# A change to a kernel

A Trainium2 kernel in raw Bass. Each change is traced through the code before it is run; then its result is given, and at the end why.

## The inputs

From the reference program:

~~~python
kernel_name = 'mk_prb_d1_jaxref_r4_0970cb'
_drawn_inputs = setup_inputs
def setup_inputs(seed: int=0):
    np.random.seed(seed)
    _w = jnp.asarray
    def _L0_attn_setup():
        import jax, jax.numpy as jnp
        import numpy as np
        B, L, D = (2, 512, 256)
        H, HD = (16, 64)
        LD = 64
        key = jax.random.key(seed)
        ks = jax.random.split(key, 6)
        s = lambda fan_in: 1.0 / np.sqrt(fan_in)
        x_bld = jax.random.normal(ks[0], (B, L, D), dtype=jnp.float32)
        Wq = jax.random.normal(ks[1], (D, H, HD), dtype=jnp.float32) * s(D)
        Wkv_down = jax.random.normal(ks[2], (D, LD), dtype=jnp.float32) * s(D)
        Wk_up = jax.random.normal(ks[3], (LD, H, HD), dtype=jnp.float32) * s(LD)
        Wv_up = jax.random.normal(ks[4], (LD, H, HD), dtype=jnp.float32) * s(LD)
        Wout = jax.random.normal(ks[5], (H, HD, D), dtype=jnp.float32) * s(H * HD)
        return {'x_bld': x_bld, 'Wq': Wq, 'Wkv_down': Wkv_down, 'Wk_up': Wk_up, 'Wv_up': Wv_up, 'Wout': Wout}
    _L0_attn_in = _L0_attn_setup()
    def _L0_ffn_setup():
        import jax, jax.numpy as jnp
        import numpy as np
        D_MODEL = 256
        key = jax.random.key(seed)
        k_x, k_w, k_a1, k_a2 = jax.random.split(key, 4)
        x = jax.random.normal(k_x, (4, 512, D_MODEL), dtype=jnp.float32)
        weight = jax.random.normal(k_w, (D_MODEL, D_MODEL), dtype=jnp.float32) * 0.02
        aux_weight1 = jax.random.normal(k_a1, (D_MODEL, D_MODEL), dtype=jnp.float32) * 0.02
        aux_weight2 = jax.random.normal(k_a2, (D_MODEL, D_MODEL), dtype=jnp.float32) * 0.02
        bias = jnp.zeros((D_MODEL,), dtype=jnp.float32)
        return {'x': x, 'weight': weight, 'aux_weight1': aux_weight1, 'aux_weight2': aux_weight2, 'bias': bias}
    _L0_ffn_in = _L0_ffn_setup()
    _d = {'L0_attn_x_bld': _L0_attn_in['x_bld'], 'L0_attn_Wq': _L0_attn_in['Wq'], 'L0_attn_Wkv_down': _L0_attn_in['Wkv_down'], 'L0_attn_Wk_up': _L0_attn_in['Wk_up'], 'L0_attn_Wv_up': _L0_attn_in['Wv_up'], 'L0_attn_Wout': _L0_attn_in['Wout'], 'L0_ffn_weight': _L0_ffn_in['weight'], 'L0_ffn_aux_weight1': _L0_ffn_in['aux_weight1'], 'L0_ffn_aux_weight2': _L0_ffn_in['aux_weight2'], 'L0_ffn_bias': _L0_ffn_in['bias']}
    _x0 = _d['L0_attn_x_bld']
    _d['L0_attn_x_bld'] = jax.random.normal(jax.random.fold_in(jax.random.key(seed), 1), (8, 1024, 256), dtype=_x0.dtype)
    del _x0
    return _d
def setup_inputs(seed=0):
    import zlib
    import numpy as np
    out = dict(_drawn_inputs(seed))
    spreads = {'L0_ffn_bias': (0.0, 0.1)}
    factors = {}
    for name, (base, spread) in spreads.items():
        noise = np.random.default_rng([zlib.crc32(name.encode()), seed]).standard_normal(out[name].shape)
        drawn = base * np.exp(spread * noise) if base else spread * noise
        out[name] = jnp.asarray(drawn.astype(out[name].dtype))
    for name, factor in factors.items():
        out[name] = (out[name] * factor).astype(out[name].dtype)
    return out
~~~

## The kernel

This version passes the check below. Parts that the changes do not touch are left out, as marked.

~~~python
# ... lines 1 to 3 stand in the diff
ALU = mybir.AluOpType
ACT = mybir.ActivationFunctionType
AX = mybir.AxisListType
F32 = mybir.dt.float32
F32R = mybir.dt.float32r
P = 128
BANK = 512
LATENT = 64
HEADS, HD = 16, 64
OCTET = 8
OCTETS = HEADS // OCTET
PAIRS = OCTET // 2
MAX_BANKS = 3
LOWEST = -3.0e38
EPS = 1e-5
SEGMENT_BLOCKS = [[3, 7, 4, 0], [5, 6, 2, 1]]
PLACE = {0: 0, 3: 1, 4: 2, 7: 3, 1: 0, 2: 1, 5: 2, 6: 3}
BLOCKS = 8
SEGMENTS = 2 * OCTETS
UNITS = 4 * SEGMENTS
# ... lines 24 to 31 stand in the diff
    return 0 if block in SEGMENT_BLOCKS[0] else 1
def octet_of(unit):
    return unit % UNITS // OCTET
def first_step(unit):
    n, r = divmod(unit, UNITS)
    return n * STEPS + sum(block_of(u) + 1 for u in range(r))
def key_block(unit, s):
    return block_of(unit) if s == 0 else s - 1
def max_chunks(unit):
# ... lines 41 to 127 stand in the diff
    for j in range(PAIRS):
        plan += two_parts("Q", (0, j)) + [("QL", (0, j))]
    maxima = [[("MAX", c) for c in max_chunks(u)] for u in range(AHEAD)]
    return (plan + [("W", "turn others")] + maxima[0] + [("W", "fold wvo"), ("MT", 0)] + maxima[1]
            + [("W", "fold wff"), ("MT", 1)])
P0_ITEMS = ("T", "K", "KN", "Q")
P1_ITEMS = ("MT", "R", "O", "F")
class Count:
    def __init__(self, plan):
        self.at = {}
        n = {}
        for kind, key in plan:
            group = "P0" if kind in P0_ITEMS else "P1" if kind in P1_ITEMS else kind
            for name in {group, kind}:
                self.at[name, kind, key] = n.get(name, 0)
                n[name] = n.get(name, 0) + 1
    def has(self, kind, key):
        return (kind, kind, key) in self.at
    def of(self, kind, key):
        return self.at[kind, kind, key]
    def p0(self, kind, key):
        return self.at["P0", kind, key]
    def p1(self, kind, key):
        return self.at["P1", kind, key]
# ... lines 152 to 160 stand in the diff
            return ctx.enter_context(nc.sbuf_tensor(name, shape, dt))
        names = []
        def sem(name):
            names.append(ctx.enter_context(nc.semaphore(name)))
# ... lines 165 to 167 left out
        k_hilo = [sb(f"k_hilo{i}", [P, L], F32R) for i in range(2)]
        k_ones = [sb(f"k_ones{i}", [LATENT + 1, L], F32R) for i in range(2)]
        latent = [sb(f"latent{i}", [P, BLOCKS, LATENT]) for i in range(2)]
# ... lines 171 to 177 stand in the diff
        y = sb("y", [P, Y_SLOTS, BANK])
        norm = sb("norm", [P, Y_SLOTS, BANK])
        wqk_hi = sb("wqk_hi", [P, C, HEADS * LATENT], F32R)
# ... lines 181 to 188 left out
        ident_f = sb("ident_f", [P, LATENT])
        ident2 = sb("ident2", [P, LATENT], F32R)
        ones = sb("ones", [P, LATENT])
# ... lines 192 to 203 stand in the diff
        max_bank = [ps[:, ST_BANKS + i, :] for i in range(MAX_BANKS)]
        y_bank, p1_bank = ps[:, 5, :], ps[:, 7, :]
        wq_banks = [ps[:, n, :] for n in (2, 3, 4, 7)]
# ... lines 207 to 218 left out
        xn_ready = sem("xn_ready")
        p0_full = sem("p0_full")
        p0_hi = sem("p0_hi")
        p0_free = sem("p0_free")
        q_twice = [sem(f"q_twice{j}") for j in range(PAIRS)]
        max_full = sem("max_full")
        max_free = sem("max_free")
# ... lines 226 to 232 left out
        y_copied = sem("y_copied")
        p1_full = sem("p1_full")
        p1_free = sem("p1_free")
        sums_gathered = [sem(f"sums_gathered{i}") for i in range(Y_SLOTS)]
        recip_done = sem("recip_done")
        recips_out = [sem(f"recips_out{i}") for i in range(Y_SLOTS)]
        recips_spread = [sem(f"recips_spread{i}") for i in range(Y_SLOTS)]
        y_normal = sem("y_normal")
        tanh_done = sem("tanh_done")
        ff_added = sem("ff_added")
# ... lines 243 to 245 left out
        wk_in, wv_in = p_sum[0:LATENT, 0, :], p_sum[0:LATENT, 1, :]
        acc_flat = acc[:, :, :].rearrange("p a n -> p (a n)")
        wkT = acc_flat[:, 0:512].rearrange("p (j n) -> p j n", n=LATENT)
# ... lines 249 to 255 stand in the diff
        aux1T = norm[:, 0, :].rearrange("p (c n) -> p c n", c=C)
        wkv_in = norm[:, 1, 0:C * LATENT].rearrange("p (c n) -> p c n", c=C)
        def x_blocks(xT, c, seg):
# ... lines 259 to 262 left out
        def load_all(sp):
            for dst, src, signal in (
# ... lines 265 to 270 left out
                (w_in, weight.rearrange("(c p) n -> p c n", p=P), others_loaded),
                (aux2_in, aux2.rearrange("(c p) n -> p c n", p=P), others_loaded),
                (bias_all[:, :], bias.rearrange("(a n) -> a n", a=1).broadcast_to([P, D]),
# ... lines 274 to 281 stand in the diff
            nc.gpsimd.memset(ident_f[:, :], 0.0).then_inc(consts_made, 1)
            nc.gpsimd.memset(causal[:, :], 0.0).then_inc(consts_made, 1)
            pool.wait_ge(consts_made, 3)
# ... lines 285 to 300 left out
        def fold_on_pe(pe, what, p0_uses):
            def square(bank, left, right):
                for c in range(C):
                    for k in range(C):
                        last = nc.tensor.matmul(ps[:, bank, c * D:(c + 1) * D],
# ... lines 306 to 418 left out
        def tensor_program(pe, plan, p0_banks):
# ... lines 420 to 428 left out
            def p0_ready():
                if n_p0 >= len(p0_banks):
                    pe.wait_ge(p0_free, n_p0 - len(p0_banks) + 1)
# ... lines 432 to 434 left out
            for kind, key in plan:
# ... lines 436 to 490 left out
                elif kind == "R":
# ... lines 492 to 494 left out
                    for g in range(2):
# ... lines 496 to 498 left out
                        last = nc.tensor.matmul(p1_bank[g * LATENT:(g + 1) * LATENT, :], ones[:, :],
# ... lines 500 to 502 left out
                elif kind in ("O0", "O"):
# ... lines 504 to 506 left out
                    for j in (0, 1) if kind == "O0" else (2, 3):
                        last = nc.tensor.matmul(p1_bank[:, 0:D], norm[:, key % Y_SLOTS, j * P:(j + 1) * P],
                                                wvo[:, octet_of(key) * PAIRS + j, :],
                                                start=(j == 0), stop=(j == PAIRS - 1))
                    if kind == "O":
                        last.then_inc(p1_full, 1)
                        n_p1 += 1
                elif kind == "F":
                    p1_ready()
                    tok = slice(key[1] * P, (key[1] + 1) * P)
                    three_passes(p1_bank[:, 0:D], lambda a, c: (xT_hi, xT_lo)[a][:, c, tok],
                                 lambda b, c: (wff_hi, wff_lo)[b][:, c, :]).then_inc(p1_full, 1)
                    n_p1 += 1
# ... lines 520 to 529 stand in the diff
                elif kind in ("K0", "K"):
                    if kind == "K0":
                        p0_ready()
                        pe.wait_ge(p0_free, count.p0("T", (key[0], 1, 1)) + 1)
                    tok = slice(key[1] * HALF, (key[1] + 1) * HALF)
                    last = three_passes(p0_bank, lambda a, c: (wkv_hi, wkv_lo)[a][:, c, :],
                                        lambda b, c: (xT_hi, xT_lo)[b][:, c, tok],
                                        chunks=[0 if kind == "K0" else 1])
                    if kind == "K":
                        last.then_inc(p0_full, 1)
                        n_p0 += 1
                elif kind == "KN":
                    p0_ready()
                    pe.wait_ge(p0_free, count.p0("K", (key, 1)) + 1)
                    for kb in range(BLOCKS):
                        last = nc.tensor.matmul(p0_bank[:, kb * LATENT:(kb + 1) * LATENT],
# ... lines 546 to 570 left out
        def scalar_program(act, plan, p0_banks):
# ... lines 572 to 575 left out
            for kind, key in plan:
# ... lines 577 to 599 left out
                elif kind == "MT":
                    act.wait_ge(p1_full, count.p1(kind, key) + 1)
# ... lines 602 to 604 left out
                    nc.scalar.activation(neg_rows[:, n % 4, :], p1_bank[0:OCTET, 0:P], ACT.Copy,
                                         scale=-1.0).then_inc(p1_free, 1)
                elif kind == "R":
                    act.wait_ge(p1_full, count.p1(kind, key) + 1)
                    if key >= Y_SLOTS:
                        act.wait_ge(p1_full, count.p1("O", key - Y_SLOTS) + 1)
                    nc.scalar.activation(norm[0:LATENT + 1, key % Y_SLOTS, :],
                                         p1_bank[0:LATENT + 1, :],
                                         ACT.Copy).then_inc(p1_free, 1)
# ... lines 614 to 620 stand in the diff
                elif kind == "LN2":
                    act.wait_ge(var_ready, count.of("LN1", key) + 1)
                    nc.scalar.activation(ln[:, 1, :], ln[:, 0, :], ACT.Sqrt).then_inc(sqrt_done, 1)
                elif kind in P0_ITEMS:
                    act.wait_ge(p0_full, count.p0(kind, key) + 1)
                    p0_bank = p0_banks[count.p0(kind, key) % len(p0_banks)]
                    if kind == "T":
                        b, c, half = key
                        nc.scalar.activation(xT_hi[:, c, half * HALF:(half + 1) * HALF], p0_bank,
                                             ACT.Copy).then_inc(p0_hi, 2)
                    elif kind == "K":
                        par, tok = key[0] % 2, slice(key[1] * HALF, (key[1] + 1) * HALF)
                        nc.scalar.activation(k_hilo[par][:, tok], p0_bank,
                                             ACT.Copy).then_inc(p0_hi, 1)
                        nc.scalar.activation(k_ones[par][0:LATENT, tok], p0_bank[0:LATENT, :],
                                             ACT.Copy).then_inc(p0_hi, 1)
                    elif kind == "KN":
# ... lines 638 to 643 stand in the diff
                        for g in range(2):
                            rows = slice(g * LATENT, (g + 1) * LATENT)
                            nc.scalar.activation(q_hi[seg % 2][rows, 2 * j + g, :],
                                                 p0_bank[rows, :], ACT.Copy).then_inc(p0_hi, 1)
        def vector_program(dve, plan, p0_banks):
            count = Count(plan)
            n_max = n_chain = 0
# ... lines 651 to 655 left out
            for kind, key in plan:
                if kind == "MAX":
                    unit, h, k0, w = key
                    dve.wait_ge(max_full, n_max + 1)
                    bank = max_bank[n_max % MAX_BANKS][:, 0:w]
                    if h == 0 and k0 == 0 and count.has("MT", unit - 4):
                        dve.wait_ge(p1_full, count.p1("MT", unit - 4) + 1)
                    if k0 + w == (block_of(unit) + 1) * P:
# ... lines 664 to 666 left out
                        ends = h == OCTET - 1
# ... lines 668 to 677 left out
                elif kind == "RC":
                    slot = key % Y_SLOTS
# ... lines 680 to 682 left out
                elif kind == "NM":
                    slot = key % Y_SLOTS
                    dve.wait_ge(recips_spread[slot], 32 * (key // Y_SLOTS + 1))
                    dve.wait_ge(y_copied, key + 1)
                    nc.vector.tensor_tensor(norm[:, slot, :], y[:, slot, :], norm[:, slot, :],
                                            ALU.mult).then_inc(y_normal, 1)
                elif kind == "O":
                    i = block_of(key)
                    dve.wait_ge(p1_full, count.p1(kind, key) + 1)
                    if octet_of(key) == 0:
                        dve.wait_ge(ff_added, count.of("FA", (key // UNITS, i)) + 1)
                    else:
                        dve.wait_ge(p1_free, count.p1("O", key - OCTET) + 1)
                    nc.vector.tensor_tensor(acc[:, i, :], acc[:, i, :], p1_bank[:, 0:D],
                                            ALU.add).then_inc(p1_free, 1)
                elif kind == "F":
# ... lines 699 to 705 stand in the diff
                    b, i = key
                    n = count.of("FA", key)
# ... lines 708 to 714 stand in the diff
                elif kind == "LN0":
                    b, k = key
                    dve.wait_ge(x_loaded, 16 * (count.of("LN1", b) + 1))
                    for i in (2 * k, 2 * k + 1):
                        last = nc.vector.bn_stats(stats[:, i, :], x_in[:, i, :])
                    chained(last)
                elif kind == "LN1":
                    for i in range(BLOCKS):
                        last = nc.vector.bn_aggr(mean_var[:, i, :], stats[:, i, :])
                    chained(last)
                    nc.vector.tensor_scalar(ln[:, 0, :], mean_var[:, :, 1], EPS, None,
                                            ALU.add).then_inc(var_ready, 1)
                elif kind == "LN3":
                    dve.wait_ge(sqrt_done, count.of("LN2", key) + 1)
# ... lines 729 to 732 left out
                                                    ALU.mult))
                    chained(nc.vector.tensor_scalar(ln[:, 3, :], ln[:, 4, :], -0.5, 1.5, ALU.mult,
                                                    ALU.add))
# ... lines 736 to 748 stand in the diff
                        b, c, half = key
                        tok = slice(half * HALF, (half + 1) * HALF)
                        nc.vector.tensor_tensor(xT_lo[:, c, tok], p0_bank,
                                                xT_hi[:, c, tok].bitcast(F32),
                                                ALU.subtract).then_inc(p0_free, 1)
                    elif kind == "KL":
                        par, tok = key[0] % 2, slice(key[1] * HALF, (key[1] + 1) * HALF)
# ... lines 756 to 763 stand in the diff
                            rows = slice(g * LATENT, (g + 1) * LATENT)
                            last = nc.vector.tensor_tensor(
                                q_lo[seg % 2][0:LATENT, 2 * j + g, :], p0_bank[rows, :],
                                q_hi[seg % 2][rows, 2 * j + g, :].bitcast(F32), ALU.subtract)
                        last.then_inc(p0_free, 1)
        def gpsimd_program(pool, plan):
            count = Count(plan)
            for kind, key in plan:
# ... lines 772 to 774 left out
                slot = t % PT_SLOTS
# ... lines 776 to 783 left out
                sums = p_sum[:, unit % SUM_SLOTS, part]
                if s == 1:
                    if g == 0 and unit >= SUM_SLOTS:
                        pool.wait_ge(p1_full, count.p1("R", unit - SUM_SLOTS) + 1)
                    other = probs[:, (t - 1) % PT_SLOTS, part]
                else:
                    other = sums
# ... lines 791 to 799 stand in the diff
                    seg, j = key
                    sp.wait_ge(p0_hi, 2 * count.p0(kind, key) + 2)
                    top, low = slice(0, LATENT), slice(LATENT, P)
# ... lines 803 to 807 left out
                elif kind == "MT":
                    n = count.of(kind, key)
                    sp.wait_ge(p1_free, count.p1(kind, key) + 1)
# ... lines 811 to 813 left out
                elif kind == "RG":
                    slot = key % Y_SLOTS
                    sp.wait_ge(p1_free, count.p1("R", key) + 1)
                    sp.dma_start(row_sums[:, slot, :], norm[0:P:LATENT, slot, :]
                                 ).then_inc(sums_gathered[slot], 16)
                elif kind == "RO":
                    slot = key % Y_SLOTS
                    sp.wait_ge(recip_done, count.of("RC", key) + 1)
                    sp.dma_start(recips[slot], row_sums[:, slot, :]).then_inc(recips_out[slot], 16)
                elif kind == "RB":
                    slot = key % Y_SLOTS
                    sp.wait_ge(recips_out[slot], 16 * (key // Y_SLOTS + 1))
                    for g in range(2):
                        row = recips[slot:slot + 1, g * PAIRS:(g + 1) * PAIRS, :]
                        sp.dma_start(norm[g * LATENT:(g + 1) * LATENT, slot, :],
                                     row.rearrange("a j q -> a (j q)").broadcast_to([LATENT, BANK])
                                     ).then_inc(recips_spread[slot], 16)
# ... lines 831 to 843 stand in the diff
            turned = sum(k == "MT" for k, _ in plan)
            for i in range(min(4, turned)):
                sp.wait_ge(row_placed[i], 16 * ((turned - i + 3) // 4))
            outputs = sum(k == "O" and octet_of(u) == 1 for k, u in plan)
# ... lines 848 to 854 stand in the diff
                    tensor_program(pe, plan, p0_banks)
                @block.scalar
                def _(act):
                    scalar_program(act, plan, p0_banks)
                @block.vector
                def _(dve):
                    vector_program(dve, plan, p0_banks)
                @block.gpsimd
                def _(pool):
                    if make_constants:
                        make_constants(pool)
                    gpsimd_program(pool, plan)
                @block.sync
# ... lines 868 to 879 stand in the diff
    import numpy as np
    import concourse.bacc as bacc
    from concourse.bass_utils import run_bass_kernel_spmd
    nc = bacc.Bacc("TRN2", target_bir_lowering=False, num_devices=1)
    arrays, args = {}, []
    for name in _INS:
        a = np.ascontiguousarray(inputs[name])
        arrays[f"in_{name}"] = a
        args.append(nc.dram_tensor(f"in_{name}", a.shape, F32, kind="ExternalInput").ap())
    shape = arrays["in_L0_attn_x_bld"].shape
    args.append(nc.dram_tensor("out_x", shape, F32, kind="ExternalOutput").ap())
# ... lines 891 to 893 left out
~~~

## The check

Each version is built for the chip and then run in the instruction-level simulator with its race detector on. The run must end, and the outputs must be finite and agree with the reference within bounds. A version can fail by a data race, a semaphore race, a deadlock, NaN or inf, wrong values, a read of memory that it has not written, or a refusal by the build. The simulator fills memory that was never written with NaN and refuses most reads of bytes that still belong to an earlier tile.

## Change 1, to the kernel above

~~~diff
--- before.py
+++ after.py
@@ -1,3 +1,4 @@
+import itertools
 from contextlib import ExitStack
 import concourse.bass as bass
 from concourse import mybir
@@ -24,8 +25,7 @@
 STEPS = OCTETS * BLOCKS * (BLOCKS + 1) // 2
 SEG_STEPS = STEPS // SEGMENTS
 AHEAD = 2
-LAG = 2
-ST_BANKS, PT_SLOTS, Y_SLOTS, SUM_SLOTS = 2, 4, 3, 3
+ST_BANKS, PT_SLOTS, Y_SLOTS, SUM_SLOTS = 2, 6, 3, 3
 def block_of(unit):
     return SEGMENT_BLOCKS[unit // 4 % 2][unit % 4]
 def segment_kind(block):
@@ -41,87 +41,337 @@
     keys = (block_of(unit) + 1) * P
     cuts = [(0, min(keys, BANK))] + ([(BANK, keys - BANK)] if keys > BANK else [])
     return [(unit, h, k0, w) for h in range(OCTET) for k0, w in cuts]
-OFF_PE = ("X", "QL", "TL", "KL", "FT", "FA", "RG", "RC", "RO", "RB", "NM", "LN0", "LN1", "LN2", "LN3",
-          "LN4")
+PE_TIME = {"ST": (462, 665), "PV": (846, 1070), "R": (846, 1070), "MT": (60, 330), "O0": (864, 1100),
+           "O": (864, 1100), "F": (708, 920), "T": (440, 660), "K0": (693, 900), "K": (693, 900),
+           "KN": (900, 1100), "Q0": (693, 900), "Q": (693, 900)}
+ACT_TIME = {"ST": (510, 650), "PV": (510, 650), "MT": (255, 310), "R": (510, 650),
+            "FT": (420, 470), "LN2": (4000, 1800), "T": (510, 650), "K": (1180, 1300),
+            "KN": (510, 650), "Q": (1230, 1300)}
+DVE_TIME = {"QL": (1300, 1400), "TL": (620, 720), "KL": (670, 770), "O": (350, 480),
+            "F": (340, 450), "FA": (700, 950), "RC": (850, 1000), "NM": (750, 900),
+            "LN0": (800, 900), "LN1": (1500, 1600), "LN3": (2000, 2200), "LN4": (700, 1300)}
+LANDING = {"Q": 2600, "MT": 2200, "X": 6000, "RG": 2200, "RO": 2200, "RB": 3200}
+NARROW = ("PV", "R")
+INTO_NARROW, OUT_OF_NARROW = 140, 180
+BATCH = 3
+SOON = 60
+class Order:
+    def __init__(self, batches):
+        self.batches, self.units = batches, batches * UNITS
+        self.steps = [(u, s) for u in range(self.units) for s in range(block_of(u) + 1)]
+        self.plan, self.later = [], []
+        self.free = dict.fromkeys(("PE", "ACT", "DVE", "POOL", "SP"), 0.0)
+        self.narrow = False
+        self.n_st = self.n_pv = self.n_max = self.n_p0 = self.n_f = 0
+        self.exp, self.masked, self.pv = [], [], []
+        self.rows = {u: 0.0 for u in range(AHEAD)}
+        self.max_free, self.max_end, self.turned = [], {}, set(range(AHEAD))
+        self.y_copied, self.normal, self.xn, self.turned_x = {-1: 0.0}, {}, {}, {}
+        self.q_ready = {(0, j): 0.0 for j in range(PAIRS)}
+        self.p0_free = self.p1_free = 0.0
+        self.open = {}
+        self.maxima = [c for u in range(AHEAD, self.units) for c in max_chunks(u)]
+        self.max_at = list(itertools.accumulate([c[3] / (OCTET * P) for c in self.maxima], initial=0))
+        self.turns, self.sums, self.outs = [], [], []
+        self.summed, self.out, self.added, self.kn = set(), set(), set(), {0}
+        self.p0 = [item for b in range(batches) for item in self.p0_items(b)]
+        self.f = [(b * STEPS + s * SEG_STEPS + 3 * k + 1, (b, i)) for b in range(batches)
+                  for s in range(2) for k, i in enumerate(SEGMENT_BLOCKS[s])]
+        self.x_at = [(b * STEPS + 2 * SEG_STEPS - 4, b + 1) for b in range(batches - 1)]
+    def p0_items(self, b):
+        at, out = b * STEPS, []
+        for s in range(SEGMENTS):
+            seg, more = b * SEGMENTS + s + 1, b + 1 < self.batches
+            t = at + s * SEG_STEPS
+            if s == SEGMENTS - 1 and more:
+                t -= 6
+                turns = [("T", (b + 1, c, half)) for half in range(2) for c in range(2)]
+                rest = [("K", (b + 1, 0)), ("K", (b + 1, 1)), ("KN", b + 1)]
+                out += [(t + 1.2 * n, *item) for n, item in enumerate(turns + rest)]
+                t += 9
+            if s < SEGMENTS - 1 or more:
+                out += [(t + (1.5 if s == SEGMENTS - 1 else 2) * j, "Q", (seg, j)) for j in range(PAIRS)]
+        return out
+    def run(self, engine, ready, times):
+        start = max(self.free[engine], ready)
+        self.free[engine] = start + times[0]
+        return start + times[1]
+    def on_pe(self, kind, ready, times=None):
+        takes, late = times or PE_TIME[kind]
+        narrow = kind in NARROW
+        turn = (INTO_NARROW if narrow else OUT_OF_NARROW) if narrow != self.narrow else 0
+        self.narrow = narrow
+        start = max(self.free["PE"], ready)
+        if ready > self.free["PE"]:
+            start += 90
+        self.free["PE"] = start + turn + takes
+        return start + turn + late
+    def after(self, when, kind, key):
+        self.later.append((when, kind, key))
+        self.later.sort(key=lambda item: item[0])
+    def flush(self):
+        while self.later and self.later[0][0] <= self.free["PE"] + 100:
+            when, kind, key = self.later.pop(0)
+            self.plan.append((kind, key))
+            if kind in ("QL", "TL", "KL"):
+                self.p0_free = self.run("DVE", when, DVE_TIME[kind])
+                if kind == "TL":
+                    self.turned_x[key] = self.p0_free
+            elif kind == "FT":
+                self.after(self.run("ACT", when, ACT_TIME[kind]), "FA", key)
+            elif kind == "FA":
+                self.run("DVE", when, DVE_TIME[kind])
+                self.added.add(key)
+            elif kind == "X":
+                end = self.run("SP", when, (150, LANDING[kind]))
+                for k in range(4):
+                    self.after(end + 1000 * k, "LN0", (key, k))
+            elif kind == "LN0":
+                end = self.run("DVE", when, DVE_TIME[kind])
+                if key[1] == 3:
+                    self.after(end, "LN1", key[0])
+            elif kind == "LN1":
+                self.after(self.run("DVE", when, DVE_TIME[kind]), "LN2", key)
+            elif kind == "LN2":
+                self.after(self.run("ACT", when, ACT_TIME[kind]), "LN3", key)
+            elif kind == "LN3":
+                end = self.run("DVE", when, DVE_TIME[kind])
+                for k in range(2):
+                    self.after(end + 1000 * k, "LN4", (key, k))
+            elif kind == "LN4":
+                self.xn[key] = self.run("DVE", when, DVE_TIME[kind])
+            elif kind in ("RG", "RO", "RB"):
+                end = self.run("SP", when, (150, LANDING[kind]))
+                self.after(end, {"RG": "RC", "RO": "RB", "RB": "NM"}[kind], key)
+            elif kind == "RC":
+                self.after(self.run("DVE", when, DVE_TIME[kind]), "RO", key)
+            elif kind == "NM":
+                self.normal[key] = self.run("DVE", when, DVE_TIME[kind])
+                self.outs.append((self.n_st / 2, key))
+    def choices(self):
+        out = []
+        now = self.n_st / 2
+        if self.n_st < 2 * len(self.steps):
+            t, g = divmod(self.n_st, 2)
+            u, s = self.steps[t]
+            old = t - PT_SLOTS
+            if u in self.rows and old < self.n_pv and self.slots_left(u, s, old):
+                ready = max(self.rows[u] if s == 0 else 0, self.exp[self.n_st - 2] if self.n_st > 1 else 0,
+                            max(self.pv[old], self.masked[2 * old + 1]) - 600 if old >= 0 else 0)
+                out.append((ready, None, self.place_st))
+        if self.n_max < len(self.maxima):
+            u, h, k0, w = self.maxima[self.n_max]
+            if u - 4 in self.turned or u < 4 + AHEAD:
+                q = self.q_ready.get((u // 4, h // 2))
+                if q is not None:
+                    bank = self.max_free[-MAX_BANKS] if self.n_max >= MAX_BANKS else 0
+                    out.append((max(q, bank), self.max_at[self.n_max], self.place_max))
+        if "P1" in self.open:
+            out.append((0, now - 0.5, self.place_p1_half))
+        else:
+            if self.turns:
+                out.append((max(self.max_end[self.turns[0]], self.p1_free), now - 9, self.place_mt))
+            if self.outs and self.block_added(self.outs[0][1]):
+                at, u = self.outs[0]
+                out.append((max(self.normal[u], self.p1_free), at, self.place_o))
+            if self.n_f < len(self.f):
+                at, (b, i) = self.f[self.n_f]
+                if b in self.kn:
+                    out.append((self.p1_free, at, self.place_f))
+        if "P0" in self.open:
+            out.append((0, now - 0.5, self.place_p0_half))
+        elif self.n_p0 < len(self.p0):
+            at, kind, key = self.p0[self.n_p0]
+            ready = self.p0_ready(kind, key)
+            if ready is not None:
+                out.append((max(ready, self.p0_free), at, self.place_p0))
+        return out
+    def block_added(self, u):
+        return (u // UNITS, block_of(u)) in self.added
+    def slots_left(self, u, s, old):
+        if old >= 0 and block_of(self.steps[old][0]) == 0 and self.steps[old][0] not in self.summed:
+            return False
+        return s == 0 or u < SUM_SLOTS or u - SUM_SLOTS in self.summed
+    def p0_ready(self, kind, key):
+        if kind == "T":
+            b, c, half = key
+            if self.n_f < 8 * b or (b, 2 * half + 1) not in self.xn:
+                return None
+            return self.xn[b, 2 * half + 1]
+        if kind == "K":
+            return self.turned_x.get((key[0], 1, 1))
+        if kind == "Q":
+            return 0 if self.n_st >= 2 * SEG_STEPS * (key[0] - 1) else None
+        return 0
+    def place_st(self, ready):
+        t, g = divmod(self.n_st, 2)
+        u, s = self.steps[t]
+        self.plan.append(("ST", (t, u, s, g)))
+        end = self.run("ACT", self.on_pe("ST", ready), ACT_TIME["ST"])
+        self.exp.append(end)
+        self.masked.append(self.run("POOL", end, (670, 720) if s == 0 else (1320, 1370)))
+        self.n_st += 1
+        if g == 1 and s == block_of(u):
+            self.sums.append((self.masked[-1], u))
+    def place_max(self, ready):
+        u, h, k0, w = self.maxima[self.n_max]
+        self.plan.append(("MAX", self.maxima[self.n_max]))
+        slot = max(0.42 * w + 16, 112)
+        end = self.on_pe("MAX", ready, (slot, 0.84 * w + 0))
+        whole = k0 + w == (block_of(u) + 1) * P
+        dve = (w + 80) / 0.96 if whole else 605
+        last = h == OCTET - 1 and whole
+        dve += 300 if last and k0 else 0
+        self.max_free.append(self.run("DVE", end, (dve, dve + (180 if whole else 130))))
+        self.n_max += 1
+        if last:
+            self.max_end[u] = self.max_free[-1]
+            self.turns.append(u)
+    def place_mt(self, ready):
+        u = self.turns.pop(0)
+        self.plan.append(("MT", u))
+        self.turned.add(u)
+        self.p1_free = self.run("ACT", self.on_pe("MT", ready), ACT_TIME["MT"])
+        self.rows[u] = self.run("SP", self.p1_free, (150, LANDING["MT"]))
+    def place_o(self, ready):
+        self.open["P1"] = self.outs.pop(0)[1]
+        self.plan.append(("O0", self.open["P1"]))
+        self.on_pe("O0", ready)
+    def place_p1_half(self, ready):
+        u = self.open.pop("P1")
+        self.plan.append(("O", u))
+        self.out.add(u)
+        self.p1_free = self.run("DVE", self.on_pe("O", ready), DVE_TIME["O"])
+    def place_f(self, ready):
+        key = self.f[self.n_f][1]
+        self.plan.append(("F", key))
+        self.n_f += 1
+        self.p1_free = self.run("DVE", self.on_pe("F", ready), DVE_TIME["F"])
+        self.after(self.p1_free, "FT", key)
+    def place_r(self, ready):
+        u = self.sums.pop(0)[1]
+        self.summed.add(u)
+        self.plan.append(("R", u))
+        self.p1_free = self.run("ACT", self.on_pe("R", ready), ACT_TIME["R"])
+        self.after(self.p1_free, "RG", u)
+    def place_p0(self, ready):
+        at, kind, key = self.p0[self.n_p0]
+        self.n_p0 += 1
+        if kind in ("Q", "K"):
+            self.plan.append((kind + "0", key))
+            self.on_pe(kind + "0", ready)
+            self.open["P0"] = (kind, key)
+            return
+        self.plan.append((kind, key))
+        end = self.run("ACT", self.on_pe(kind, ready), ACT_TIME[kind])
+        if kind == "KN":
+            self.kn.add(key)
+            self.p0_free = end + 100
+        else:
+            self.after(end, "TL", key)
+            self.p0_free = 1e12
+            b, c, half = key
+            if c == 1 and half == 0:
+                for k in range(2, 4):
+                    self.after(end + 1000 * (k - 2), "LN4", (b, k))
+    def place_p0_half(self, ready):
+        kind, key = self.open.pop("P0")
+        self.plan.append((kind, key))
+        end = self.run("ACT", self.on_pe(kind, ready), ACT_TIME[kind])
+        self.after(end, kind + "L", key)
+        self.p0_free = 1e12
+        if kind == "Q":
+            self.q_ready[key] = self.run("SP", end, (200, LANDING["Q"]))
+    def pv_ready(self, t):
+        u, s = self.steps[t]
+        if s:
+            return max(self.exp[2 * t: 2 * t + 2])
+        return max(*self.masked[2 * t: 2 * t + 2], self.y_copied.get(u - 1, 1e12))
+    def pv_batch(self):
+        n, at = 0, self.free["PE"] + INTO_NARROW
+        for t in range(self.n_pv, self.n_st // 2):
+            u, s = self.steps[t]
+            if self.pv_ready(t) > at + SOON:
+                break
+            if s == block_of(u) and u >= Y_SLOTS and u - Y_SLOTS not in self.normal:
+                break
+            n, at = n + 1, at + 846
+            if s == block_of(u):
+                return n, True
+        return n, False
+    def place_pvs(self, n):
+        for t in range(self.n_pv, self.n_pv + n):
+            u, s = self.steps[t]
+            self.plan.append(("PV", (t, u, s)))
+            end = self.on_pe("PV", self.pv_ready(t))
+            self.pv.append(end)
+            if s == block_of(u):
+                self.y_copied[u] = self.run("ACT", max(end, self.normal.get(u - Y_SLOTS, 0)), ACT_TIME["PV"])
+        self.n_pv += n
+        while self.sum_ready() <= self.free["PE"] + SOON:
+            self.place_r(self.sum_ready())
+    def sum_ready(self):
+        if not self.sums or "P1" in self.open:
+            return 1e12
+        at, u = self.sums[0]
+        return max(at, self.p1_free) if u < Y_SLOTS or u - Y_SLOTS in self.out else 1e12
+    def build(self):
+        total = len(self.steps)
+        while True:
+            while self.x_at and len(self.added) >= BLOCKS * self.x_at[0][1] and self.n_st / 2 >= self.x_at[0][0]:
+                self.after(self.free["PE"], "X", self.x_at.pop(0)[1])
+            self.flush()
+            now, step = self.free["PE"], self.n_st / 2
+            found = self.choices()
+            n, ends = self.pv_batch()
+            waiting = self.n_st // 2 - self.n_pv
+            blocked = not any(place == self.place_st for _, _, place in found)
+            if n >= BATCH or (n and (ends or blocked) ):
+                self.place_pvs(n)
+                continue
+            if self.n_pv == total and self.sum_ready() < 1e12:
+                self.place_r(self.sum_ready())
+                continue
+            if not found:
+                if n:
+                    self.place_pvs(n); continue
+                if self.later:
+                    self.free["PE"] = max(self.free["PE"], self.later[0][0])
+                    continue
+                break
+            usable = [c for c in found if c[0] <= now + SOON]
+            due = [c for c in usable if c[1] is not None and c[1] <= step]
+            st = [c for c in usable if c[1] is None]
+            idle_act = self.free["ACT"] < now + 300
+            late = max(due, key=lambda c: step - c[1], default=None)
+            if late and (not st or step - late[1] > 1.5 or not idle_act):
+                pick = late
+            elif st:
+                pick = st[0]
+            elif late:
+                pick = late
+            elif any(c[1] <= step + 6 for c in usable):
+                pick = min((c for c in usable if c[1] <= step + 6), key=lambda c: c[1])
+            else:
+                pick = min(found, key=lambda c: c[0])
+                if self.later and self.later[0][0] < pick[0]:
+                    self.free["PE"] = max(self.free["PE"], self.later[0][0] + 1)
+                    continue
+            pick[2](pick[0])
+        return self.plan
 def two_parts(kind, key):
     return [(kind + "0", key), (kind, key)]
 def body_plan(batches):
-    n_steps = batches * STEPS
-    slots = [[] for _ in range(n_steps + 15)]
-    due = [[] for _ in slots]
-    first = [[] for _ in slots]
-    for b in range(batches):
-        for s in range(SEGMENTS):
-            at = b * STEPS + s * SEG_STEPS
-            for j, k in enumerate((0, 2, 3, 5)):
-                due[at + k] += two_parts("Q", (b * SEGMENTS + s + 1, j))
-                first[at + k + 1].append(("QL", (b * SEGMENTS + s + 1, j)))
-            if s < 2:
-                for k, i in enumerate(SEGMENT_BLOCKS[s]):
-                    due[at + 2 * k + 1].append(("F", (b, i)))
-                    due[at + 2 * k + 2].append(("FT", (b, i)))
-                    due[at + 2 * k + 3].append(("FA", (b, i)))
-        at = b * STEPS + 2 * SEG_STEPS
-        due[at - 8].append(("X", b + 1))
-        for k in range(4):
-            due[at - 1 + k].append(("LN0", (b + 1, k)))
-            due[at + 5 + k].append(("LN4", (b + 1, k)))
-        due[at + 3].append(("LN1", b + 1))
-        due[at + 4].append(("LN2", b + 1))
-        due[at + 5].insert(0, ("LN3", b + 1))
-        for k in range(4):
-            due[at + 9 + k].append(("T", (b + 1, k // 2, k % 2)))
-            first[at + 10 + k].append(("TL", (b + 1, k // 2, k % 2)))
-        for k in range(2):
-            due[at + 14 + k] += two_parts("K", (b + 1, k))
-            first[at + 15 + k].append(("KL", (b + 1, k)))
-        due[at + 17].append(("KN", b + 1))
-    for u in range(batches * UNITS):
-        last = first_step(u) + block_of(u)
-        soon = 2 if u >= batches * UNITS - 3 else 0
-        due[last + (3 if block_of(u) == 0 else 6 - soon)].append(("R", u))
-        due[last + 7 - soon].append(("RG", u))
-        due[last + 8 - soon].append(("RC", u))
-        due[last + 9 - soon].append(("RO", u))
-        due[last + 10 - soon].append(("RB", u))
-        due[last + 12 - soon].append(("NM", u))
-        due[last + 14 - soon].append(("O", u))
-    stream = [c for u in range(AHEAD, batches * UNITS + AHEAD) for c in max_chunks(u)]
-    sent = n = 0
-    step_of = [(u, s) for u in range(batches * UNITS) for s in range(block_of(u) + 1)]
-    for t, slot in enumerate(slots):
-        chunks, turns = [], []
-        while n < len(stream) and sent < OCTET * P * (t + 1):
-            chunks.append(("MAX", stream[n]))
-            sent += stream[n][3]
-            n += 1
-            if n == len(stream) or stream[n][0] != stream[n - 1][0]:
-                turns.append(("MT", stream[n - 1][0]))
-        for item in turns:
-            due[t + 2].insert(0, item)
-        p1 = [item for item in due[t] if item[0] in ("MT", "R", "F", "O")]
-        p1 = [two_parts(*item) if item[0] == "O" else [item] for item in p1] + [[], [], []]
-        others = [item for item in due[t] if item[0] not in ("MT", "R", "F", "O")]
-        st = [[("ST", (t, *step_of[t], g))] if t < n_steps else [] for g in range(2)]
-        pv = [("PV", (t - LAG, *step_of[t - LAG]))] if LAG <= t < n_steps + LAG else []
-        work = first[t] + st[0] + p1[0] + st[1] + others + p1[1] + pv + sum(p1[2:], [])
-        n_chunks = len(chunks)
-        on_pe = [k for k, item in enumerate(work) if item[0] not in OFF_PE]
-        for k, item in enumerate(work):
-            slot.append(item)
-            if k in on_pe:
-                done = on_pe.index(k) + 1
-                while len(chunks) > (len(on_pe) - done) * n_chunks / len(on_pe):
-                    slot.append(chunks.pop(0))
-        slot += chunks
-    return [item for slot in slots for item in slot]
+    return Order(batches).build()
 def first_plan():
     plan = [("LN0", (0, k)) for k in range(4)]
     plan += [("LN1", 0), ("LN2", 0), ("W", "constants"), ("LN3", 0)]
-    plan += [("LN4", (0, k)) for k in range(4)]
-    plan += [("W", "turn wq"), ("T", (0, 0, 0)), ("W", "fold wqk")]
-    for k in range(4):
-        plan += [("T", (0, k // 2, k % 2))] * (k > 0) + [("TL", (0, k // 2, k % 2))]
+    plan += [("LN4", (0, k)) for k in range(2)]
+    plan += [("W", "turn wq"), ("T", (0, 0, 0)), ("T", (0, 1, 0)), ("W", "fold wqk")]
+    plan += [("LN4", (0, k)) for k in range(2, 4)]
+    plan += [("TL", (0, 0, 0)), ("TL", (0, 1, 0))]
+    for c in range(2):
+        plan += [("T", (0, c, 1)), ("TL", (0, c, 1))]
     for k in range(2):
         plan += two_parts("K", (0, k)) + [("KL", (0, k))]
     plan.append(("KN", 0))
@@ -152,9 +402,8 @@
 def build(nc, x, Wq, Wkv_down, Wk_up, Wv_up, Wout, weight, aux1, aux2, bias, out):
     B, L, D = x.shape
     C = D // P
-    IN_BODY = 2
     HALF = 4 * P
-    assert L == BLOCKS * P and D == 256 and B % IN_BODY == 0
+    assert L == BLOCKS * P and D == 256
     ctx = ExitStack()
     with ctx:
         def sb(name, shape, dt=F32):
@@ -171,7 +420,7 @@
         probs = sb("probs", [P, PT_SLOTS, 2 * BANK])
         p_sum = sb("p_sum", [P, SUM_SLOTS, 2 * BANK])
         x_in = sb("x_in", [P, BLOCKS, D])
-        xn = sb("xn", [P, BLOCKS, D])
+        xn = sb("xn", [P, BLOCKS // 2, D])
         acc = sb("acc", [P, BLOCKS, D])
         xT_hi = sb("xT_hi", [P, C, L], F32R)
         xT_lo = sb("xT_lo", [P, C, L], F32R)
@@ -192,12 +441,12 @@
         causal = sb("causal", [P, BANK])
         maxima = sb("maxima", [P, 4, OCTET])
         maxima0 = sb("maxima0", [P, 4, OCTET])
-        neg_rows = sb("neg_rows", [OCTET, 4, P], F32R)
-        ff = sb("ff", [P, 4, D])
+        ff = sb("ff", [P, 2, D])
         stats = sb("stats", [P, BLOCKS, 6])
         mean_var = sb("mean_var", [P, BLOCKS, 2])
         ln = sb("ln", [P, 5, BLOCKS])
-        row_sums = sb("row_sums", [OCTET, Y_SLOTS, P])
+        rows = sb("rows", [32 + OCTET, 4, P], F32R)
+        neg_rows, row_sums = rows[0:OCTET, :, :], rows[32:32 + OCTET, 0:Y_SLOTS, :].bitcast(F32)
         recips = nc.dram_tensor("recips", [Y_SLOTS, OCTET, P], F32, kind="Internal").ap()
         ps = ctx.enter_context(nc.psum_tensor("ps", [P, 8, BANK], F32))
         st_bank = [ps[:, i, :] for i in range(ST_BANKS)]
@@ -249,7 +498,7 @@
         wvT = acc_flat[:, 512:1024].rearrange("p (j n) -> p j n", n=LATENT)
         aux12 = acc_flat[:, 1024:1536].rearrange("p (c n) -> p c n", c=C)
         wT = acc_flat[:, 1536:2048].rearrange("p (c n) -> p c n", c=C)
-        wout_in = xn[:, :, :]
+        wout_in = probs[:, 4:6, :].rearrange("p a n -> p (a n)").rearrange("p (j d) -> p j d", d=D)
         w_in = y[:, 0, :].rearrange("p (c n) -> p c n", c=C)
         aux1_in = y[:, 1, :].rearrange("p (c n) -> p c n", c=C)
         aux2_in = y[:, 2, :].rearrange("p (c n) -> p c n", c=C)
@@ -274,8 +523,6 @@
                  others_loaded),
                 (wout_in, Wout.rearrange("(j a) k o -> (a k) j o", a=2), others_loaded),
             ):
-                if dst is wout_in:
-                    sp.wait_ge(p0_full, 4)
                 sp.dma_start(dst, src).then_inc(signal, 16)
         def make_constants(pool):
             nc.gpsimd.memset(ident[:, :], 0.0).then_inc(consts_made, 1)
@@ -520,10 +767,10 @@
                 elif kind == "T":
                     p0_ready()
                     b, c, half = key
-                    pe.wait_ge(xn_ready, 4 * (count.of("LN3", b) + 1))
+                    pe.wait_ge(xn_ready, 4 * count.of("LN3", b) + 2 * half + 2)
                     for k in range(4):
                         last = nc.tensor.transpose(p0_bank[:, k * P:(k + 1) * P],
-                                                   xn[:, 4 * half + k, c * P:(c + 1) * P],
+                                                   xn[:, k, c * P:(c + 1) * P],
                                                    ident[:, :])
                     last.then_inc(p0_full, 1)
                     n_p0 += 1
@@ -614,7 +861,7 @@
                 elif kind == "FT":
                     n = count.of("F", key)
                     act.wait_ge(p1_free, count.p1("F", key) + 1)
-                    nc.scalar.activation(ff[:, 2 + n % 2, :], ff[:, n % 2, :],
+                    nc.scalar.activation(ff[:, n % 2, :], ff[:, n % 2, :],
                                          ACT.Tanh).then_inc(tanh_done, 1)
                 elif kind == "W":
                     fold_on_act(act, key)
@@ -638,6 +885,8 @@
                         nc.scalar.activation(
                             latent[key % 2][:, :, :].rearrange("p b n -> p (b n)"), p0_bank,
                             ACT.Copy).then_inc(p0_hi, 2)
+                        act.wait_ge(p0_hi, 2 * count.p0(kind, key) + 2)
+                        act.sem_inc(p0_free, 1)
                     elif kind == "Q":
                         seg, j = key
                         segment_left(seg)
@@ -699,7 +948,7 @@
                     n = count.of("F", key)
                     dve.wait_ge(p1_full, count.p1(kind, key) + 1)
                     if n >= 2:
-                        dve.wait_ge(tanh_done, n - 1)
+                        dve.wait_ge(ff_added, n - 1)
                     nc.vector.tensor_tensor(ff[:, n % 2, :], bias_all[:, :], p1_bank[:, 0:D],
                                             ALU.add).then_inc(p1_free, 1)
                 elif kind == "FA":
@@ -708,7 +957,7 @@
                     dve.wait_ge(tanh_done, n + 1)
                     if b > 0:
                         dve.wait_ge(stored[segment_kind(i)], 16 * b * BLOCKS // 2)
-                    nc.vector.tensor_tensor(acc[:, i, :], x_in[:, i, :], ff[:, 2 + n % 2, :],
+                    nc.vector.tensor_tensor(acc[:, i, :], x_in[:, i, :], ff[:, n % 2, :],
                                             ALU.add).then_inc(ff_added, 1)
                 elif kind == "W":
                     fold_on_dve(dve, key)
@@ -736,13 +985,18 @@
                     chained(nc.vector.tensor_tensor(ln[:, 1, :], ln[:, 2, :], ln[:, 3, :],
                                                     ALU.mult))
                 elif kind == "LN4":
-                    for i in (2 * key[1], 2 * key[1] + 1):
-                        last = nc.vector.tensor_scalar(xn[:, i, :], x_in[:, i, :],
+                    b, k = key
+                    if k >= 2:
+                        dve.wait_ge(p0_full, count.p0("T", (b, 1, 0)) + 1)
+                    elif b > 1:
+                        dve.wait_ge(p0_full, count.p0("T", (b - 1, 1, 1)) + 1)
+                    for i in (2 * k, 2 * k + 1):
+                        last = nc.vector.tensor_scalar(xn[:, i % 4, :], x_in[:, i, :],
                                                        mean_var[:, i, 0:1], ln[:, 1, i:i + 1],
                                                        ALU.subtract, ALU.mult)
                     last.then_inc(xn_ready, 1)
-                elif kind in ("TL", "KL", "KN", "QL"):
-                    n = count.p0(kind if kind == "KN" else kind[0], key)
+                elif kind in ("TL", "KL", "QL"):
+                    n = count.p0(kind[0], key)
                     dve.wait_ge(p0_hi, 2 * n + 2)
                     p0_bank = p0_banks[n % len(p0_banks)]
                     if kind == "TL":
@@ -756,8 +1010,6 @@
                         nc.vector.tensor_tensor(k_hilo[par][LATENT:P, tok], p0_bank[LATENT:P, :],
                                                 k_hilo[par][LATENT:P, tok].bitcast(F32),
                                                 ALU.subtract).then_inc(p0_free, 1)
-                    elif kind == "KN":
-                        dve.sem_inc(p0_free, 1)
                     elif kind == "QL":
                         seg, j = key
                         for g in range(2):
@@ -791,9 +1043,7 @@
                 pool.wait_ge(pool_done, 2 * t + g - 1)
                 nc.gpsimd.tensor_tensor(sums, other, probs[:, slot, part],
                                         ALU.add).then_inc(pool_done, 1)
-        x_by_turn = x.rearrange("(t n) l d -> t n l d", n=IN_BODY)
-        out_by_turn = out.rearrange("(t n) l d -> t n l d", n=IN_BODY)
-        def sync_program(sp, plan, turn):
+        def sync_program(sp, plan):
             count = Count(plan)
             for kind, key in plan:
                 if kind == "Q":
@@ -831,13 +1081,11 @@
                 elif kind == "O" and octet_of(key) == 1:
                     i = block_of(key)
                     sp.wait_ge(p1_free, count.p1(kind, key) + 1)
-                    sp.dma_start(out_by_turn[turn, key // UNITS, i * P:(i + 1) * P, :],
+                    sp.dma_start(out[key // UNITS, i * P:(i + 1) * P, :],
                                  acc[:, i, :]).then_inc(stored[segment_kind(i)], 16)
                 elif kind == "X":
                     sp.wait_ge(ff_added, BLOCKS * key)
-                    at = (turn + key // IN_BODY) % (B // IN_BODY) if key >= IN_BODY else turn
-                    nxt = x_by_turn[at, key % IN_BODY]
-                    sp.dma_start(x_in[:, :, :], nxt.rearrange("(i p) d -> p i d", p=P)
+                    sp.dma_start(x_in[:, :, :], x[key].rearrange("(i p) d -> p i d", p=P)
                                  ).then_inc(x_loaded, 16)
             for j in range(PAIRS):
                 sp.wait_ge(q_twice[j], 32 * sum(k == "Q" and key[1] == j for k, key in plan))
@@ -848,7 +1096,7 @@
             if outputs:
                 for s in range(2):
                     sp.wait_ge(stored[s], 16 * outputs // 2)
-        def run(plan, turn, p0_banks, load=None, make_constants=None):
+        def run(plan, p0_banks, load=None, make_constants=None):
             with nc.Block() as block:
                 @block.tensor
                 def _(pe):
@@ -868,12 +1116,10 @@
                 def _(sp):
                     if load:
                         load(sp)
-                    sync_program(sp, plan, turn)
+                    sync_program(sp, plan)
             nc.all_engine_barrier(sems_to_clear=range(names[0].num, names[-1].num + 1))
-        run(first_plan(), 0, [ps[:, 6, :], ps[:, 0, :], ps[:, 1, :]], load_all, make_constants)
-        plan = body_plan(IN_BODY)
-        with nc.Fori(0, B // IN_BODY) as turn:
-            run(plan, turn, [ps[:, 6, :]])
+        run(first_plan(), [ps[:, 6, :], ps[:, 0, :], ps[:, 1, :]], load_all, make_constants)
+        run(body_plan(B), [ps[:, 6, :]])
 _INS = ["L0_attn_x_bld", "L0_attn_Wq", "L0_attn_Wkv_down", "L0_attn_Wk_up", "L0_attn_Wv_up",
         "L0_attn_Wout", "L0_ffn_weight", "L0_ffn_aux_weight1", "L0_ffn_aux_weight2", "L0_ffn_bias"]
 def kernel(**inputs):
~~~

### Trace

1. The hunks in order.
- `itertools` is imported, `LAG` and `OFF_PE` go, and `PT_SLOTS` goes from 4 to 6.
- The fixed slot plan becomes a modelled scheduler, `Order`, over all B batches.
- `first_plan` puts both half-0 transposes before "fold wqk", and `LN4` 2 and 3 after it.
- `xn` holds 4 blocks and `ff` 2. `neg_rows` and `row_sums` share `rows` at partitions 0..7 and 32..39. `wout_in` moves to `probs[:, 4:6]` and its wait goes.
- `T` waits on `xn_ready` per half. `FT` works in place. The release after `KN` moves from DVE to ACT.
- `F` waits on `ff_added`, and `LN4` waits on `p0_full`.
- The `Fori` and the per-turn views go. Body B=8 is one block.

2. Space per partition. `probs` grows 2·1024·4 = 8192 B. `xn` gives back 4096, `ff` 2048, and `row_sums` 1536 (it now lies in the 2048 B of `rows`). The net is +512 B. Several declarations are left out, so the total cannot be formed; the growth is small.

3. `wout_in`: slots 4 and 5 are 2·1024 floats, viewed as j=8 by d=256, which equals Wout's 8 head pairs by 256. The old `probs` had only slots 0..3, so no older view can lie there. The removed wait for `p0_full` 4 protected `xn` from being overwritten before its transposes, and `xn` is no longer the target. The body's first `probs` write follows `all_engine_barrier`. Nothing is left for that wait to guard.

4. `xn` with 4 blocks. In the first plan, LN4 k=0,1 fill slots 0..3 and `xn_ready` is 2. T(0,0,0) and T(0,1,0) wait for 4·0+0+2 = 2. LN4 k=2 waits for `p0_full` ≥ 2, which is both half-0 reads. T(0,0,1) waits for 4. In the body, batch 1 has LN3 count 0, giving the same numbers. Batch 2 LN4 k=0 waits for T(1,1,1), whose half-1 reads are last in `p0_items` order. T(2,·,0) waits for 4+2 = 6, and batch 7 half 1 waits for 24+4 = 28. Within each plan, every overwrite is covered by its wait.

5. Could that wait deadlock DVE? In `Order`, LN4 k=2,3 are queued only when T with c == 1, half == 0 is placed, and T half 1 needs `(b, 3) in self.xn`. In the first plan PE issues T(0,1,0) before "fold wqk" and DVE reaches LN4 2 after it. No cycle forms.

6. First-plan banks. The list is [6, 0, 1]; T(0,1,0) now holds bank 0 across "fold wqk" while its TL comes afterwards. Does the fold use bank 0? Its body is left out. Printed are `wq_banks` 2, 3, 4, 7 and the argument `p0_uses`. The question stays unseen and carries residual risk only.

7. The KN release. ACT issues the copy (`p0_hi` +2), waits for 2·count+2, then `sem_inc(p0_free)`. `p0_free` now has increments from ACT and DVE. First plan: KN has count 6, and PE waits for `p0_free` ≥ 6 before it. Q(0,2) has count 9 and waits for 9−3+1 = 7. Could QL(0,0) supply the 7th in place of KN? QL waits for `p0_hi` ≥ 16, which the Q copies supply; ACT issues those after the release. The order is forced. In the body one bank serialises all uses.

8. `ff` in place. F n waits for `ff_added` ≥ n−1, so FA n−2 is complete. FT n waits for F's `p1_free`, and FA n for `tanh_done` n+1. F 2 waits for 1, F 63 for 62. This is a DVE wait on DVE's own work, so FA n−2 must precede F n in the plan. `place_f` queues FT at `p1_free`, and `flush` emits it at PE+100 before another F becomes usable at +60. FA follows about 470 ns later plus any ACT backlog, while F n+1 needs about 1370 ns. Due times are 3 steps apart, so FA n−2 should land first.

9. FA for b > 0 waits for `stored[...]` ≥ 64·b, so O of all the previous batch's blocks in that segment kind must precede it in the plan. Kind-1 units 12..15 end at the batch boundary. The chain RG to NM takes about 9.5 µs, roughly 3 to 4 steps at about 3 µs. The kind-1 F items are due at offset 19, or 13 with the six-step advance. The final `min(found)` branch could place F sooner, but only with PE idle and no item within six steps; modelled PE load per step exceeds that of the other engines, making a long idle unlikely.

10. Do the other dependencies precede their users in the plan? ST needs `u in self.rows` (MT placed) and `old < self.n_pv`. For a one-step unit, whose R reads `probs` directly, `slots_left` demands its R. For s ≥ 1 it demands R of u−3. PV at a unit's end demands NM of u−3, R demands O of u−3, and MAX demands Q and MT(u−4). O demands FA. An open O0 or K0 blocks other P1 or P0 work, because `sum_ready` returns 1e12 and the `open` tests stand in `choices`. All point backwards.

11. Overwrites across batches. T(b+1) needs `n_f >= 8 * (b+1)`, so PE reads xT for F first. Q(seg) needs segment seg−1 started, so ST of seg−2 is placed. The `segment_left` body is left out. K and KN by parity replace batch b−1, whose exponentials and y copies ACT passed a batch earlier. X(1) waits for `ff_added` 8, and batch 1 LN0 waits for `x_loaded` 16. X(7) waits for 56.

12. `max_chunks` now stops at the last unit 127. Body MT covers 2..127 = 126 turns; the final `row_placed` waits are (126−i+3)//4 = 32, 32, 31, 31, summing to 126. Outputs: 8·8 = 64, so each `stored` ends at 512. Q: 31 segments of 4, with `q_twice` at 32·31 each.

13. `rows`: partition starts 0 and 32 are legal, byte ranges are on disjoint partitions, and shapes remain [8, 4, 128] and [8, 3, 128]. The bitcast keeps 4 bytes.

14. The tail of `build`: `break` needs nothing found, no PV ready and `later` empty. Units 124..126 keep their sum chains in `later` while the last PVs become ready, so truncation is unlikely.

15. No certain fault is found. The riskiest new access is the LN4 overwrite of half-size `xn`, closed by `dve.wait_ge(p0_full, count.p0("T", (b, 1, 0)) + 1)`. Remaining doubt lies in the unseen fold banks and in a generated order that could deadlock. The forecast is a pass.

Verdict before the run: it passes the check (chance of passing: 75 in 100).

### Result

The version deadlocked.

~~~text
DeadlockException: Deadlock detected!
simulate(): machine quiescent with 14 timeline(s) still parked — deadlock:
  Core 0: DVE waits for SP, SP waits for ACT, ACT waits for PE, PE waits for DVE.
  Core 0: DVE is stuck at I-20640 (TensorTensor, kernel.py:960): stored1 (Sem148) is 16 and must be >= 64. SP I-28909 (DMACopy, kernel.py:1084) would add 16, but SP is stuck at it; 30 more instructions would add to it.
  Core 0: SP is stuck at I-28909 (DMACopy, kernel.py:1084): p1_free (Sem133) is 58 and must be >= 59. ACT I-15299 (Activation, kernel.py:858) would add
~~~

## Trying a fix

Step 9 of the trace already found the wait and judged the early placement unlikely. Here `stored1`, at 16 against 64, means FA of batch 1, with three octet-1 outputs of batch 0 missing; SP, at `p1_free` 58 against 59, holds the second. `Order` must gate F; the step 8 self-wait gets a gate too.

~~~diff
--- before.py
+++ after.py
@@ -177,5 +177,5 @@
             if self.n_f < len(self.f):
                 at, (b, i) = self.f[self.n_f]
-                if b in self.kn:
+                if b in self.kn and self.f_allowed(b, i):
                     out.append((self.p1_free, at, self.place_f))
         if "P0" in self.open:
@@ -187,4 +187,9 @@
                 out.append((max(ready, self.p0_free), at, self.place_p0))
         return out
+    def f_allowed(self, b, i):
+        if self.n_f >= 2 and self.f[self.n_f - 2][1] not in self.added:
+            return False
+        at = (b - 1) * UNITS + OCTET + 4 * segment_kind(i)
+        return b == 0 or all(u in self.out for u in range(at, at + 4))
     def block_added(self, u):
         return (u // UNITS, block_of(u)) in self.added
@@ -338,4 +343,10 @@
                 if self.later:
                     self.free["PE"] = max(self.free["PE"], self.later[0][0])
+                    continue
+                if waiting and now < self.pv_ready(self.n_pv) < 1e12:
+                    self.free["PE"] = self.pv_ready(self.n_pv)
+                    continue
+                if self.sum_ready() < 1e12:
+                    self.place_r(self.sum_ready())
                     continue
                 break
~~~

F of a later batch, and so its FT and FA, now follows the four O items whose stores FA awaits, and F n follows FA n-2. The O items need only earlier work, so the gate closes no circle. Gating F can leave `found` empty more often; the added lines before `break` advance to a pending PV or place R instead of truncating. Another order fault, such as NM placed before its PV, may still show. Chance of passing: 70 in 100.

The patched version passed the check.

The run confirms that the generated order now ends and agrees with the reference; the patched version was not run on a chip. The patch cures the fault by forcing the awaited O items into the plan before F. F of a later batch can no longer serve as filler work for PE until those O items are placed. No run tested the gate on FA n-2 or the lines before `break` alone, so neither is proven necessary.

## Why change 1 failed

The rule comes from the code: DVE runs its plan in order, so every O item whose store `FA` awaits must stand before `FA`. `FA` is queued only after F, so gating F suffices.

The old fixed slots protected the wait: `FA` (1, 5) fell at slot 93, unit 15's O at 71 + 14 = 85.

A chip would hang too: the Trainium skill's TensorE page gives VectorE a strict FIFO queue, so nothing passes the waiting `FA`.

The trace in hindsight. Step 9 found the right wait and the right units, then closed on a guess: "a long idle unlikely". No long idle is needed. Once no score step and no due item is usable at `now + SOON`, and no usable item lies within `step + 6`, the last branch takes the smallest ready time from `found`. F's ready time is only `self.p1_free`, often already past, and its due step is not consulted. The `later` test does not stop it, since it needs an event earlier than that ready time. That branch is the likely one; the run does not show which was taken.

Step 10 named a condition in the code for each dependency it listed. For `FA` on `stored`, step 9 had none to name, and its "13 with the six-step advance" was no lower bound.

Step 8's order of `FA` n−2 before F n also rested on modelled times. That is a doubt about the argument, not a second fault shown. The patched version turns it into a condition in `f_allowed`.

Step 15 called the `LN4` overwrite the riskiest new access and forecast a pass. The fault lay in the wait that step 9 had found, and step 15 kept it only as a general doubt about the generated order.

To carry over. When a generated order replaces a fixed plan, list every semaphore wait in the engine programs and find what forces its producers into the plan first: a scheduler condition, or fixed slots as in the old plan. Where a producer may stand later in the plan, show that nothing it needs is queued behind the wait. A due step or modelled time that merely makes the order probable does not close the wait.
